# Token-phase input prefetch: loading and splitting x one group earlier, with the ACT and DVE stage order rearranged to suit

A Trainium2 kernel in raw Bass, reviewed for correctness before it was run.

## The reference

~~~python
import numpy as np
import jax
import jax.numpy as jnp
def _softmax(x, axis=-1):
    return jax.nn.softmax(x, axis=axis)
def _gelu(x):
    return jax.nn.gelu(x, approximate=True)
def _silu(x):
    return jax.nn.silu(x)
def _sigmoid(x):
    return jax.nn.sigmoid(x)
def _layernorm(x, axis=-1, eps=1e-05):
    m = jnp.mean(x, axis=axis, keepdims=True)
    v = jnp.var(x, axis=axis, keepdims=True)
    return (x - m) / jnp.sqrt(v + eps)
def _scatter_add(tgt, idx, src, axis=0):
    return tgt.at[idx].add(src)
def _segment_sum(src, seg, n):
    return jax.ops.segment_sum(src, seg, n)
kernel_name = 'mk_vit_tower_d1_tok_img1024_r4_df9e49'
def setup_inputs(seed: int=0):
    np.random.seed(seed)
    _w = jnp.asarray
    def _rec_inputs():
        import jax
        import jax.numpy as jnp
        _rk = jax.random.key(seed)
        x = -0.000356955 + 1 * jax.random.normal(jax.random.fold_in(_rk, 1), (64, 3, 224, 224), jnp.float32)
        return x
    x = _rec_inputs()
    def _L0_tok_setup():
        import jax, jax.numpy as jnp
        import numpy as np
        PATCH = 16
        EMBED = 256
        key = jax.random.key(seed)
        kx, kw = jax.random.split(key, 2)
        x = jax.random.normal(kx, (128, 3, 224, 224), dtype=jnp.float32)
        in_feat = PATCH * PATCH * 3
        W = jax.random.normal(kw, (EMBED, in_feat), dtype=jnp.float32) * 0.02
        b = jnp.zeros((EMBED,), dtype=jnp.float32)
        return {'x': x, 'W': W, 'b': b}
    _L0_tok_all = _L0_tok_setup()
    _L0_tok_in = {k: v for k, v in _L0_tok_all.items() if k in ('W', 'b')}
    del _L0_tok_all
    def _L0_attn_setup():
        import jax, jax.numpy as jnp
        import numpy as np
        INPUT_SIZE = 256
        STATE_SIZE = 256
        OUTPUT_SIZE = 256
        key = jax.random.key(seed)
        ks = jax.random.split(key, 8)
        B, T = (8, 512)
        u = jax.random.normal(ks[0], (B, T, INPUT_SIZE), dtype=jnp.float32)
        log_A = jax.random.normal(ks[1], (STATE_SIZE,), dtype=jnp.float32) * 0.5
        sB = 1.0 / np.sqrt(INPUT_SIZE)
        sC = 1.0 / np.sqrt(STATE_SIZE)
        sD = 1.0 / np.sqrt(INPUT_SIZE)
        W_B = jax.random.uniform(ks[2], (STATE_SIZE, INPUT_SIZE), jnp.float32, -sB, sB)
        b_B = jax.random.uniform(ks[3], (STATE_SIZE,), jnp.float32, -sB, sB)
        W_C = jax.random.uniform(ks[4], (OUTPUT_SIZE, STATE_SIZE), jnp.float32, -sC, sC)
        b_C = jax.random.uniform(ks[5], (OUTPUT_SIZE,), jnp.float32, -sC, sC)
        W_D = jax.random.uniform(ks[6], (OUTPUT_SIZE, INPUT_SIZE), jnp.float32, -sD, sD)
        b_D = jax.random.uniform(ks[7], (OUTPUT_SIZE,), jnp.float32, -sD, sD)
        log_dt = jnp.full((1,), -1.0, dtype=jnp.float32)
        return {'u': u, 'log_A': log_A, 'W_B': W_B, 'b_B': b_B, 'W_C': W_C, 'b_C': b_C, 'W_D': W_D, 'b_D': b_D, 'log_dt': log_dt}
    _L0_attn_all = _L0_attn_setup()
    _L0_attn_in = {k: v for k, v in _L0_attn_all.items() if k in ('log_A', 'W_B', 'b_B', 'W_C', 'b_C', 'W_D', 'b_D', 'log_dt')}
    del _L0_attn_all
    def _L0_ffn_setup():
        import jax, jax.numpy as jnp
        import numpy as np
        D = 256
        H = 4
        HD = D // H
        E = 8
        FF = 1024
        CAP_FACTOR = 1.0
        def _ln(x, g, b, eps=1e-05):
            mu = jnp.mean(x, -1, keepdims=True)
            v = jnp.mean((x - mu) ** 2, -1, keepdims=True)
            return (x - mu) * jax.lax.rsqrt(v + eps) * g + b
        def _mha(x, w, b, ow, ob):
            L, N, _ = x.shape
            qkv = x @ w.T + b
            q, k, v = jnp.split(qkv, 3, axis=-1)
            rh = lambda t: t.reshape(L, N, H, HD).transpose(1, 2, 0, 3)
            q, k, v = (rh(q), rh(k), rh(v))
            scores = jnp.einsum('nhld,nhmd->nhlm', q, k) / np.float32(np.sqrt(HD))
            attn = jax.nn.softmax(scores, axis=-1)
            o = jnp.einsum('nhlm,nhmd->nhld', attn, v).transpose(2, 0, 1, 3).reshape(L, N, D)
            return o @ ow.T + ob
        def _moe(x, wg, w1, b1, w2, b2):
            L, N, _ = x.shape
            S = L * N
            cap = int(CAP_FACTOR * S) // E
            xf = x.reshape(S, D)
            gates = jax.nn.softmax(xf @ wg, axis=-1)
            idx = jnp.argmax(gates, axis=-1)
            mask1 = jax.nn.one_hot(idx, E, dtype=x.dtype)
            loc = jnp.sum((jnp.cumsum(mask1, 0) - 1.0) * mask1, -1).astype(jnp.int32)
            keep = loc < cap
            gate_val = jnp.take_along_axis(gates, idx[:, None], -1)[:, 0]
            slot = jnp.where(keep, idx.astype(jnp.int32) * cap + loc, E * cap)
            disp = jnp.zeros((E * cap, D), x.dtype).at[slot].set(xf, mode='drop')
            disp = disp.reshape(E, cap, D)
            h = jnp.einsum('ecd,edf->ecf', disp, w1) + b1[:, None, :]
            y = (jnp.einsum('ecf,efd->ecd', h, w2) + b2[:, None, :]).reshape(E * cap, D)
            out = jnp.where(keep[:, None], gate_val[:, None] * y[jnp.minimum(slot, E * cap - 1)], 0.0)
            return out.reshape(L, N, D)
        key = jax.random.key(seed)
        ks = jax.random.split(key, 8)
        L, N = (256, 16)
        s = 0.02
        return {'x': jax.random.normal(ks[0], (L, N, D), jnp.float32), 'in_proj_w': jax.random.normal(ks[1], (3 * D, D), jnp.float32) * s, 'in_proj_b': jnp.zeros((3 * D,), jnp.float32), 'out_proj_w': jax.random.normal(ks[2], (D, D), jnp.float32) * s, 'out_proj_b': jnp.zeros((D,), jnp.float32), 'ln1_g': jnp.ones((D,), jnp.float32), 'ln1_b': jnp.zeros((D,), jnp.float32), 'ln2_g': jnp.ones((D,), jnp.float32), 'ln2_b': jnp.zeros((D,), jnp.float32), 'wg': jax.random.normal(ks[3], (D, E), jnp.float32) * s, 'w1': jax.random.normal(ks[4], (E, D, FF), jnp.float32) * s, 'b1': jnp.zeros((E, FF), jnp.float32), 'w2': jax.random.normal(ks[5], (E, FF, D), jnp.float32) * s, 'b2': jnp.zeros((E, D), jnp.float32)}
    _L0_ffn_all = _L0_ffn_setup()
    _L0_ffn_in = {k: v for k, v in _L0_ffn_all.items() if k in ('in_proj_w', 'in_proj_b', 'out_proj_w', 'out_proj_b', 'ln1_g', 'ln1_b', 'ln2_g', 'ln2_b', 'wg', 'w1', 'b1', 'w2', 'b2')}
    del _L0_ffn_all
    return {'x': x, 'L0_tok_W': _L0_tok_in['W'], 'L0_tok_b': _L0_tok_in['b'], 'L0_attn_log_A': _L0_attn_in['log_A'], 'L0_attn_W_B': _L0_attn_in['W_B'], 'L0_attn_b_B': _L0_attn_in['b_B'], 'L0_attn_W_C': _L0_attn_in['W_C'], 'L0_attn_b_C': _L0_attn_in['b_C'], 'L0_attn_W_D': _L0_attn_in['W_D'], 'L0_attn_b_D': _L0_attn_in['b_D'], 'L0_attn_log_dt': _L0_attn_in['log_dt'], 'L0_ffn_in_proj_w': _L0_ffn_in['in_proj_w'], 'L0_ffn_in_proj_b': _L0_ffn_in['in_proj_b'], 'L0_ffn_out_proj_w': _L0_ffn_in['out_proj_w'], 'L0_ffn_out_proj_b': _L0_ffn_in['out_proj_b'], 'L0_ffn_ln1_g': _L0_ffn_in['ln1_g'], 'L0_ffn_ln1_b': _L0_ffn_in['ln1_b'], 'L0_ffn_ln2_g': _L0_ffn_in['ln2_g'], 'L0_ffn_ln2_b': _L0_ffn_in['ln2_b'], 'L0_ffn_wg': _L0_ffn_in['wg'], 'L0_ffn_w1': _L0_ffn_in['w1'], 'L0_ffn_b1': _L0_ffn_in['b1'], 'L0_ffn_w2': _L0_ffn_in['w2'], 'L0_ffn_b2': _L0_ffn_in['b2']}
def reference(x, L0_tok_W, L0_tok_b, L0_attn_log_A, L0_attn_W_B, L0_attn_b_B, L0_attn_W_C, L0_attn_b_C, L0_attn_W_D, L0_attn_b_D, L0_attn_log_dt, L0_ffn_in_proj_w, L0_ffn_in_proj_b, L0_ffn_out_proj_w, L0_ffn_out_proj_b, L0_ffn_ln1_g, L0_ffn_ln1_b, L0_ffn_ln2_g, L0_ffn_ln2_b, L0_ffn_wg, L0_ffn_w1, L0_ffn_b1, L0_ffn_w2, L0_ffn_b2):
    import jax
    import jax.numpy as jnp
    def _L0_tok_ref(x, W, b):
        import jax, jax.numpy as jnp
        import numpy as np
        PATCH = 16
        EMBED = 256
        p = PATCH
        B, C, H, Wd = x.shape
        gh, gw = (H // p, Wd // p)
        patches = x.reshape(B, C, gh, p, gw, p).transpose(0, 1, 2, 4, 3, 5)
        patches = patches.reshape(B, gh * gw, p * p * C)
        return jnp.einsum('bnk,ek->bne', patches, W) + b
    def _L0_attn_ref(u, log_A, W_B, b_B, W_C, b_C, W_D, b_D, log_dt):
        import jax, jax.numpy as jnp
        import numpy as np
        INPUT_SIZE = 256
        STATE_SIZE = 256
        OUTPUT_SIZE = 256
        dt = jnp.exp(log_dt)
        A = -jnp.exp(log_A)
        A_bar = jnp.exp(A * dt)
        Bu = (jnp.einsum('bti,ni->btn', u, W_B) + b_B) * dt
        Bu_t = jnp.swapaxes(Bu, 0, 1)
        def step(x, bu):
            x = A_bar * x + bu
            return (x, x)
        x0 = jnp.zeros((u.shape[0], A_bar.shape[0]), dtype=u.dtype)
        _, xs = jax.lax.scan(step, x0, Bu_t)
        xs = jnp.swapaxes(xs, 0, 1)
        y = jnp.einsum('btn,on->bto', xs, W_C) + b_C + jnp.einsum('bti,oi->bto', u, W_D) + b_D
        return y
    def _L0_ffn_ref(x, in_proj_w, in_proj_b, out_proj_w, out_proj_b, ln1_g, ln1_b, ln2_g, ln2_b, wg, w1, b1, w2, b2):
        import jax, jax.numpy as jnp
        import numpy as np
        D = 256
        H = 4
        HD = D // H
        E = 8
        FF = 1024
        CAP_FACTOR = 1.0
        def _ln(x, g, b, eps=1e-05):
            mu = jnp.mean(x, -1, keepdims=True)
            v = jnp.mean((x - mu) ** 2, -1, keepdims=True)
            return (x - mu) * jax.lax.rsqrt(v + eps) * g + b
        def _mha(x, w, b, ow, ob):
            L, N, _ = x.shape
            qkv = x @ w.T + b
            q, k, v = jnp.split(qkv, 3, axis=-1)
            rh = lambda t: t.reshape(L, N, H, HD).transpose(1, 2, 0, 3)
            q, k, v = (rh(q), rh(k), rh(v))
            scores = jnp.einsum('nhld,nhmd->nhlm', q, k) / np.float32(np.sqrt(HD))
            attn = jax.nn.softmax(scores, axis=-1)
            o = jnp.einsum('nhlm,nhmd->nhld', attn, v).transpose(2, 0, 1, 3).reshape(L, N, D)
            return o @ ow.T + ob
        def _moe(x, wg, w1, b1, w2, b2):
            L, N, _ = x.shape
            S = L * N
            cap = int(CAP_FACTOR * S) // E
            xf = x.reshape(S, D)
            gates = jax.nn.softmax(xf @ wg, axis=-1)
            idx = jnp.argmax(gates, axis=-1)
            mask1 = jax.nn.one_hot(idx, E, dtype=x.dtype)
            loc = jnp.sum((jnp.cumsum(mask1, 0) - 1.0) * mask1, -1).astype(jnp.int32)
            keep = loc < cap
            gate_val = jnp.take_along_axis(gates, idx[:, None], -1)[:, 0]
            slot = jnp.where(keep, idx.astype(jnp.int32) * cap + loc, E * cap)
            disp = jnp.zeros((E * cap, D), x.dtype).at[slot].set(xf, mode='drop')
            disp = disp.reshape(E, cap, D)
            h = jnp.einsum('ecd,edf->ecf', disp, w1) + b1[:, None, :]
            y = (jnp.einsum('ecf,efd->ecd', h, w2) + b2[:, None, :]).reshape(E * cap, D)
            out = jnp.where(keep[:, None], gate_val[:, None] * y[jnp.minimum(slot, E * cap - 1)], 0.0)
            return out.reshape(L, N, D)
        y1 = _ln(x + _mha(x, in_proj_w, in_proj_b, out_proj_w, out_proj_b), ln1_g, ln1_b)
        y2 = _ln(y1 + _moe(y1, wg, w1, b1, w2, b2), ln2_g, ln2_b)
        return y2
    h = _L0_tok_ref(x, L0_tok_W, L0_tok_b)
    h = h + _L0_attn_ref(_layernorm(h, axis=-1), L0_attn_log_A, L0_attn_W_B, L0_attn_b_B, L0_attn_W_C, L0_attn_b_C, L0_attn_W_D, L0_attn_b_D, L0_attn_log_dt)
    h = h + _L0_ffn_ref(_layernorm(h, axis=-1), L0_ffn_in_proj_w, L0_ffn_in_proj_b, L0_ffn_out_proj_w, L0_ffn_out_proj_b, L0_ffn_ln1_g, L0_ffn_ln1_b, L0_ffn_ln2_g, L0_ffn_ln2_b, L0_ffn_wg, L0_ffn_w1, L0_ffn_b1, L0_ffn_w2, L0_ffn_b2)
    return h
_drawn_inputs = setup_inputs
def setup_inputs(seed=0):
    import zlib
    import numpy as np
    out = dict(_drawn_inputs(seed))
    spreads = {'L0_tok_b': (0.0, 0.1),
     'L0_ffn_in_proj_b': (0.0, 0.442),
     'L0_ffn_out_proj_b': (0.0, 0.1),
     'L0_ffn_ln1_g': (1.0, 0.2),
     'L0_ffn_ln1_b': (0.0, 0.1),
     'L0_ffn_ln2_g': (1.0, 0.2),
     'L0_ffn_ln2_b': (0.0, 0.1),
     'L0_ffn_b1': (0.0, 0.8),
     'L0_ffn_b2': (0.0, 0.8)}
    factors = {'L0_ffn_in_proj_w': 4.024, 'L0_ffn_w1': 2.816, 'L0_ffn_w2': 2.695}
    for name, (base, spread) in spreads.items():
        noise = np.random.default_rng([zlib.crc32(name.encode()), seed]).standard_normal(out[name].shape)
        drawn = base * np.exp(spread * noise) if base else spread * noise
        out[name] = jnp.asarray(drawn.astype(out[name].dtype))
    for name, factor in factors.items():
        out[name] = (out[name] * factor).astype(out[name].dtype)
    return out
~~~

## The kernel before

This version passed the check below.

Parts that the change does not touch are left out, as marked.

~~~python
import concourse.bass as bass
from concourse import mybir
from contextlib import ExitStack
F32 = mybir.dt.float32
F32R = mybir.dt.float32r
BF16 = mybir.dt.bfloat16
I32 = mybir.dt.int32
ALU = mybir.AluOpType
ACT = mybir.ActivationFunctionType
AX_X = mybir.AxisListType.X
P = 128
L, N = 64, 196
S = L * N
D = 256
FT = D // P
KP = 768
KT = KP // P
H, HD = 4, 64
HS = HD + 1
NE, FF = 8, 1024
FK = FF // P
CAP = S // NE
EPS = 1e-5
G = 2 * P
NG = S // G
BIN = S + P
BINS = NE * BIN
TILES = 6 * -(-(S // P + NE) // 6)
FOLD = 6
ROW = 2 * D + 2
OFF_GATE, OFF_S = 2 * D, 2 * D + 1
FAR = float(2 * S)
W_TOK = 0
W_B = W_TOK + KT * D
W_C = W_B + FT * D
W_D = W_C + FT * D
W_QKV = W_D + FT * D
W_OUT = W_QKV + FT * 3 * D
WCOLS = W_OUT + FT * D
class At:
    def __init__(self, t, c, u=2):
        self.t, self.c, self.u = t, c, u
    def back(self, s):
        return At(self.t, self.c - s, self.u)
    def n(self):
        return self.c if isinstance(self.t, int) else self.t * self.u + self.c
    def slot(self, r):
        return self.c % r
    def turn(self, r):
        return self.c // r if isinstance(self.t, int) else self.t * (self.u // r) + self.c // r
    def valid(self, count):
        return not isinstance(self.t, int) or 0 <= self.c < count
def wait(eng, sem, value, most=None):
# ... lines 54 to 61 left out
def run(eng, step, first, last, lo, hi, u=2):
    for c in range(first, lo):
        step(At(0, c, u))
    with eng.Fori(0, (hi - lo) // u) as t:
        for c in range(u):
            step(At(t, lo + c, u))
    for c in range(hi, last):
        step(At(0, c, u))
def build(nc, xt, w_tok, b_tok, log_a, w_b, b_b, w_c, b_c, w_d, b_d, log_dt, w_in, b_qk, b_v, w_o, b_o,
          g1, be1, g2, be2, wg, w1t, w2, b2c, out):
    h1_dram = nc.dram_tensor("h1_dram", (S, D), F32, kind="Internal").ap()
    x2_dram = nc.dram_tensor("x2_dram", (S, D), F32, kind="Internal").ap()
    bins = nc.dram_tensor("bins", (BINS + P, ROW), F32, kind="Internal").ap()
    with ExitStack() as ctx:
        def sb(name, shape, dt=F32, c=ctx):
            return c.enter_context(nc.sbuf_tensor(name, shape, dt))
        def sem(name):
            return ctx.enter_context(nc.semaphore(name))
# ... lines 80 to 104 left out
        with ExitStack() as pre:
# ... lines 106 to 116 left out
            ps_bo = pre.enter_context(nc.psum_tensor("ps_bo", [P, D], F32))
# ... lines 118 to 186 left out
                v.tensor_scalar(later_l[:], lcolf[:], partf[:, 2:3], None, ALU.is_gt)
                link(v.tensor_scalar(same_l[:], lcolf[:], partf[:, 2:3], None, ALU.is_equal))
                link(v.tensor_scalar(partf[:, 3:4], partf[:, 1:2], 1.0 - float(L * N), None, ALU.mult))
                link(v.tensor_scalar(s_tab[:], s_tab[:], partf[:, 3:4], None, ALU.add))
                link(v.tensor_scalar(partf[:, 3:4], partf[:, 1:2], -1.0, 1.0, ALU.mult, ALU.add))
                link(v.tensor_scalar(colf[:], colf[:], float(L), None, ALU.is_ge))
                link(v.tensor_scalar(first_n[:], colf[:], partf[:, 3:4], None, ALU.mult))
                link(v.tensor_tensor(first_n[:], first_n[:], same_l[:], ALU.mult))
                dve.wait_ge(c_in_sem, 14 * 16)
                link(v.tensor_tensor(r_bcd, r_bcd, r_bd, ALU.add))
                link(v.tensor_copy(bvb[:], c_bv.unsqueeze(2).to_broadcast([P, FT, P])))
                v.engine_nop().then_inc(bo_ready, 1)
                dve.wait_ge(dt_col, 2)
                v.tensor_scalar(c_bbdt, c_bb, c_dt, None, ALU.mult)
                v.tensor_scalar(c_a, c_a, c_dt, -1.0, ALU.mult, ALU.mult).then_inc(a_arg, 1)
                dve.wait_ge(act_own, 1)
                link(v.tensor_copy(decay[:], c_a.unsqueeze(2).to_broadcast([P, FT, G + N])))
                link(v.memset(decay[:, :, 0:G + N:N], 0.0))
                dve.wait_ge(bo_done, 1)
                link(v.tensor_tensor(r_bo, r_bo, ps_bo[:], ALU.add))
                dve.wait_ge(hi_done, 1)
                link(v.tensor_tensor(wl[:], wf[:], wh[:].bitcast(F32), ALU.subtract))
        def product(out_ps, pairs):
            terms = [(a, b) for (ah, al), (bh, bl) in pairs for a, b in ((ah, bh), (ah, bl), (al, bh))]
            for i, (a, b) in enumerate(terms):
                last = nc.tensor.matmul(out_ps, a, b, start=(i == 0), stop=(i == len(terms) - 1))
            return last
        def both(a, b, *idx):
            return a[idx], b[idx]
        with ExitStack() as pa:
            def pb(name, shape):
                return pa.enter_context(nc.psum_tensor(name, shape, F32))
            xf = sb("xf", [P, 2, KT * G], F32, pa)
            xh, xl = sb("xh", [P, 2, KT * G], F32R, pa), sb("xl", [P, 2, KT * G], F32R, pa)
            h = sb("h", [P, 2, 2, D], F32, pa)
            hb = sb("hb", [P, 3, 2, D], F32, pa)
            u = sb("u", [P, 2, 2, D], F32, pa)
            uh, ul = sb("uh", [P, 2, FT * G], F32R, pa), sb("ul", [P, 2, FT * G], F32R, pa)
            bu = sb("bu", [P, 2, FT, G], F32, pa)
            xs = sb("xs", [P, 2, FT, G], F32, pa)
            sh, sl = sb("sh", [P, 2, FT * G], F32R, pa), sb("sl", [P, 2, FT * G], F32R, pa)
            h1o = sb("h1o", [P, 2, 2, D], F32, pa)
            x2o = sb("x2o", [P, 2, 2, D], F32, pa)
            stats, st_x = sb("stats_a", [P, 2, 6], F32, pa), sb("stats_x", [P, 2, 6], F32, pa)
            mv, mv_x = sb("mv_a", [P, 2, 2], F32, pa), sb("mv_xa", [P, 2, 2], F32, pa)
            nrm, nrm_x = sb("nrm_a", [P, 3, 2], F32, pa), sb("nrm_x", [P, 3, 2], F32, pa)
            h1b = sb("h1b", [P, 2, 2, D], F32, pa)
            w1s = sb("w1s", [P, FK * D], F32, pa)
            w2s = sb("w2s", [P, FK * D + FK], F32, pa)
            ps_h = [pb(f"ps_h{i}", [P, D]) for i in range(2)]
            ps_t = pb("ps_t", [P, FT * G])
            ps_b = pb("ps_b", [P, FT * G])
            ps_y = [pb(f"ps_y{i}", [P, 2 * D]) for i in range(2)]
            ps_f = pb("ps_f", [P, FT * D])
            ps_fb = pb("ps_fb", [1, D])
            x_loaded = [sem(f"x_loaded{i}") for i in range(2)]
            h1_stored = [sem(f"h1_stored{i}") for i in range(2)]
            x2_stored = [sem(f"x2_stored{i}") for i in range(2)]
            x_st, x_mv, x_sd, x_rs, x_nm, x2_done = (sem("a_x2" + s) for s in ("st", "mv", "sd", "rs", "nm", ""))
            sd_done, rs_done, nm_done = (sem("a_" + s) for s in ("sd_done", "rs_done", "nm_done"))
            (x_hi, x_lo, tok_done, h_done, st_done, mv_done, u_done, ut_done, u_hi, u_lo, bu_ps, bu_done,
             scan_done, s_hi, s_lo, y_done, hb_done, h1_done) = (sem("a_" + s) for s in (
                 "x_hi", "x_lo", "tok_done", "h_done", "stats_done", "meanvar_done", "u_done",
                 "uT_done", "u_hi", "u_lo", "bu_ps", "bu_done", "scan_done", "s_hi", "s_lo", "y_done", "hb_done",
                 "h1_done"))
            w1_loaded, w2_loaded, fold_ps, fold_out, fb_ps, fb_out, fb_in = (sem(s) for s in (
                "w1_loaded", "w2_loaded", "fold_ps", "fold_out", "fold_bias_ps", "fold_bias_out",
                "fold_bias_loaded"))
            h1b_done = sem("a_h1b_done")
            blk = pa.enter_context(nc.Block())
            h1_grp, x2_grp = (t.rearrange("(g s p) d -> g p s d", s=2, p=P) for t in (h1_dram, x2_dram))
            @blk.sync
            def _(sp):
                def load(m):
                    wait(sp, x_hi, m.n() - 1)
                    wait(sp, x_lo, m.n() * 2 - 2)
                    sp.dma_start(xf[:, m.slot(2), :], xt[m.n()]).then_inc(x_loaded[m.slot(2)], 16)
                def store(m):
                    wait(sp, h1b_done, m.n() + 1)
                    sp.dma_start(h1_grp[m.n()], h1b[:, m.slot(2)]).then_inc(h1_stored[m.slot(2)], 16)
                    wait(sp, x2_done, m.n() * 2 + 2)
                    sp.dma_start(x2_grp[m.n()], x2o[:, m.slot(2)]).then_inc(x2_stored[m.slot(2)], 16)
                load(At(0, 0))
                load(At(0, 1))
                sp.dma_start(b12[:], b2c).then_inc(fb_in, 16)
                sp.dma_start(w1s[:], w1t[0]).then_inc(w1_loaded, 16)
                sp.dma_start(w2s[:], w2[0]).then_inc(w2_loaded, 16)
                def next_expert(k):
                    if k.slot(FOLD) == 4:
                        wait(sp, fold_ps, k.turn(FOLD) + 1)
                        sp.dma_start(w1s[:], w1t[k.turn(FOLD) + 1]).then_inc(w1_loaded, 16)
                    elif k.slot(FOLD) == 5:
                        wait(sp, fb_ps, k.turn(FOLD) + 1)
                        sp.dma_start(w2s[:], w2[k.turn(FOLD) + 1]).then_inc(w2_loaded, 16)
                def step(k):
                    if k.valid(FOLD * (NE - 1)):
                        next_expert(k)
                    if k.back(-2).valid(NG):
                        load(k.back(-2))
                    if k.back(4).valid(NG):
                        store(k.back(4))
                run(sp, step, 0, NG + 4, 6, 42, FOLD)
                for i in range(2):
                    sp.wait_ge(h1_stored[i], 16 * ((NG + 1 - i) // 2))
                    sp.wait_ge(x2_stored[i], 16 * ((NG + 1 - i) // 2))
            @blk.scalar
            def _(act):
                def split_x(m):
                    p = m.slot(2)
                    wait(act, x_loaded[p], (m.turn(2) + 1) * 16)
                    wait(act, tok_done, m.n() * 2 - 2)
                    nc.scalar.activation(xh[:, p, :], xf[:, p, :], ACT.Copy).then_inc(x_hi, 1)
                def split_u(m):
                    wait(act, ut_done, m.n() + 1)
                    wait(act, y_done, m.n() - 1)
                    nc.scalar.activation(uh[:, m.slot(2), :], ps_t[:], ACT.Copy).then_inc(u_hi, 1)
                def inputs(m):
                    wait(act, bu_ps, m.n() + 1)
                    wait(act, scan_done, m.n() * 2 - 2)
                    for t in range(FT):
                        nc.scalar.activation(bu[:, m.slot(2), t, :], ps_b[:, t * G:(t + 1) * G], ACT.Identity,
                                             bias=c_bbdt[:, t:t + 1], scale=c_dt).then_inc(bu_done, 1)
                def split_s(m):
                    wait(act, scan_done, m.n() * 2 + 2)
                    wait(act, y_done, m.n() - 1)
                    nc.scalar.activation(sh[:, m.slot(2), :], xs[:, m.slot(2)].rearrange("p t g -> p (t g)"),
                                         ACT.Copy).then_inc(s_hi, 1)
                def dev_h(m, s):
                    wait(act, mv_done, m.n() * 2 + s + 1)
                    nc.scalar.activation(nrm[:, 0, s:s + 1], mv[:, s, 1:2], ACT.Sqrt, bias=c_eps[:]).then_inc(sd_done, 1)
                def norm_u(m, s):
                    p = m.slot(2)
                    wait(act, nm_done, m.n() * 2 + s + 1)
                    wait(act, ut_done, m.n() - 1)
                    nc.scalar.activation(u[:, p, s, :], h[:, p, s, :], ACT.Identity, bias=nrm[:, 2, s:s + 1],
                                         scale=nrm[:, 1, s:s + 1]).then_inc(u_done, 1)
                def dev_x(m):
                    wait(act, x_mv, m.n() * 2 + 2)
                    nc.scalar.activation(nrm_x[:, 0, :], mv_x[:, :, 1], ACT.Sqrt, bias=c_eps[:]).then_inc(x_sd, 1)
                def norm_x(m):
                    p = m.slot(2)
                    wait(act, x_nm, m.n() + 1)
                    wait(act, x2_stored[p], m.turn(2) * 16)
                    for s in range(2):
                        nc.scalar.activation(x2o[:, p, s, :], h1o[:, p, s, :], ACT.Identity, bias=nrm_x[:, 2, s:s + 1],
                                             scale=nrm_x[:, 1, s:s + 1]).then_inc(x2_done, 1)
                split_x(At(0, 0))
                def step(k):
                    for m, stage in ((k.back(3), inputs), (k.back(4), dev_x), (k.back(-1), split_x),
                                     (k.back(3), split_s), (k.back(4), norm_x), (k, lambda m: dev_h(m, 0)),
                                     (k.back(1), split_u), (k, lambda m: norm_u(m, 0)),
                                     (k, lambda m: dev_h(m, 1)), (k, lambda m: norm_u(m, 1))):
                        if m.valid(NG):
                            stage(m)
                    if k.slot(FOLD) == 3 and k.valid(FOLD * NE):
                        e = k.turn(FOLD)
                        wait(act, fold_ps, e + 1)
                        nc.scalar.activation(w12[:, bass.ds(e, 1), :].rearrange("p a d -> p (a d)"), ps_f[:],
                                             ACT.Copy).then_inc(fold_out, 1)
                run(act, step, 0, NG + 4, 6, 48, FOLD)
            @blk.gpsimd
            def _(pool):
                def add_bias(m):
                    p = m.slot(2)
                    wait(pool, h_done, m.n() * 2 + 2)
                    wait(pool, h1_done, m.n() - 2)
                    nc.gpsimd.tensor_tensor(hb[:, m.slot(3)], h[:, p], r_bcd.unsqueeze(1).to_broadcast([P, 2, D]),
                                            ALU.add).then_inc(hb_done, 1)
                def add_out(m):
                    p = m.slot(2)
                    wait(pool, h1_done, m.n() + 1)
                    wait(pool, h1_stored[p], m.turn(2) * 16)
                    nc.gpsimd.tensor_tensor(h1b[:, p], h1o[:, p], r_be2.unsqueeze(1).to_broadcast([P, 2, D]),
                                            ALU.add).then_inc(h1b_done, 1)
                def step(k):
                    if k.valid(NG):
                        add_bias(k)
                    if k.back(3).valid(NG):
                        add_out(k.back(3))
                run(pool, step, 0, NG + 3, 6, 48, FOLD)
            @blk.vector
            def _(dve):
                v = nc.vector
                def split_x(m, half):
                    p, c = m.slot(2), slice(half * KT * G // 2, (half + 1) * KT * G // 2)
                    wait(dve, x_hi, m.n() + 1)
                    wait(dve, tok_done, m.n() * 2 - 2)
                    v.tensor_tensor(xl[:, p, c], xf[:, p, c], xh[:, p, c].bitcast(F32), ALU.subtract).then_inc(x_lo, 1)
                def split_u(m):
                    p = m.slot(2)
                    wait(dve, u_hi, m.n() + 1)
                    wait(dve, y_done, m.n() - 1)
                    v.tensor_tensor(ul[:, p, :], ps_t[:], uh[:, p, :].bitcast(F32), ALU.subtract).then_inc(u_lo, 1)
                def scan(m, t):
                    p = m.slot(2)
                    wait(dve, bu_done, m.n() * 2 + 1 + t)
                    wait(dve, s_hi, m.n() - 1)
                    wait(dve, scan_done, m.n() * 2 - 1 + t)
                    first = isinstance(m.t, int) and m.c == 0
                    v.tensor_tensor_scan(xs[:, p, t, :], decay[:, t, bass.ds(m.n() * G % N, G)], bu[:, p, t, :],
                                         0.0 if first else xs[:, 1 - p, t, G - 1:G],
                                         ALU.mult, ALU.add).then_inc(scan_done, 1)
                def split_s(m):
                    p = m.slot(2)
                    wait(dve, s_hi, m.n() + 1)
                    wait(dve, y_done, m.n() - 1)
                    v.tensor_tensor(sl[:, p, :], xs[:, p].rearrange("p t g -> p (t g)"), sh[:, p, :].bitcast(F32),
                                    ALU.subtract).then_inc(s_lo, 1)
                def hidden(m, s):
                    p, n = m.slot(2), m.n() * 2 + s + 1
                    if s == 0:
                        wait(dve, hb_done, m.n() - 1)
                    wait(dve, u_done, m.n() * 2 - 2)
                    wait(dve, tok_done, n)
                    v.tensor_tensor(h[:, p, s, :], ps_h[s][:], r_btok, ALU.add).then_inc(h_done, 1)
                def stats_h(m, s):
                    wait(dve, h_done, m.n() * 2 + s + 1)
                    v.bn_stats(stats[:, s, :], h[:, m.slot(2), s, :]).then_inc(st_done, 1)
                def mean_h(m, s):
                    wait(dve, st_done, m.n() * 2 + s + 1)
                    wait(dve, u_done, m.n() * 2 - 2)
                    apart(dve, passed["dve"])
                    v.bn_aggr(mv[:, s, :], stats[:, s, :]).then_inc(mv_done, 1)
                def scale_h(m, s):
                    n = m.n() * 2 + s + 1
                    wait(dve, sd_done, n)
                    wait(dve, u_done, n - 2)
                    v.reciprocal(nrm[:, 1, s:s + 1], nrm[:, 0, s:s + 1]).then_inc(rs_done, 1)
                def shift_h(m, s):
                    wait(dve, rs_done, m.n() * 2 + s + 1)
                    v.scalar_tensor_tensor(nrm[:, 2, s:s + 1], mv[:, s, 0:1], -1.0, nrm[:, 1, s:s + 1], ALU.mult,
                                           ALU.mult).then_inc(nm_done, 1)
                def residual(m):
                    p = m.slot(2)
                    wait(dve, y_done, m.n() + 1)
                    wait(dve, hb_done, m.n() + 1)
                    wait(dve, h1b_done, m.n() - 1)
                    wait(dve, x2_done, m.n() * 2 - 2)
                    v.tensor_tensor(h1o[:, p], ps_y[p][:].rearrange("p (s d) -> p s d", s=2), hb[:, m.slot(3)],
                                    ALU.add).then_inc(h1_done, 1)
                def stats_x(m):
                    wait(dve, h1_done, m.n() + 1)
                    for s in range(2):
                        v.bn_stats(st_x[:, s, :], h1o[:, m.slot(2), s, :]).then_inc(x_st, 1)
                def mean_x(m):
                    wait(dve, x_st, m.n() * 2 + 2)
                    wait(dve, x2_done, m.n() * 2)
                    apart(dve, passed["dve"])
                    for s in range(2):
                        v.bn_aggr(mv_x[:, s, :], st_x[:, s, :]).then_inc(x_mv, 1)
                def scale_x(m):
                    wait(dve, x_sd, m.n() + 1)
                    v.reciprocal(nrm_x[:, 1, :], nrm_x[:, 0, :]).then_inc(x_rs, 1)
                def shift_x(m):
                    wait(dve, x_rs, m.n() + 1)
                    v.scalar_tensor_tensor(nrm_x[:, 2, :], mv_x[:, :, 0], -1.0, nrm_x[:, 1, :], ALU.mult,
                                           ALU.mult).then_inc(x_nm, 1)
                def of(stage, i):
                    return lambda m: stage(m, i)
                for half in range(2):
                    split_x(At(0, 0), half)
                def step(k):
                    for m, stage in ((k.back(3), of(scan, 0)), (k.back(3), of(scan, 1)), (k.back(4), scale_x),
                                     (k, of(hidden, 0)), (k.back(4), shift_x), (k.back(3), split_s),
                                     (k, of(stats_h, 0)), (k.back(-1), of(split_x, 0)), (k, of(mean_h, 0)),
                                     (k.back(-1), of(split_x, 1)), (k, of(hidden, 1)), (k, of(scale_h, 0)),
                                     (k, of(stats_h, 1)), (k, of(shift_h, 0)), (k.back(1), split_u),
                                     (k, of(mean_h, 1)), (k.back(3), residual), (k, of(scale_h, 1)),
                                     (k.back(3), stats_x), (k, of(shift_h, 1)), (k.back(3), mean_x)):
                        if m.valid(NG):
                            stage(m)
                    if k.slot(FOLD) == 5 and k.valid(FOLD * NE):
                        e = k.turn(FOLD)
                        wait(dve, fb_ps, e + 1)
                        if isinstance(k.t, int):
                            dve.wait_ge(fb_in, 16)
                        row = b12[0:1, bass.ds(e, 1), :].rearrange("p a d -> p (a d)")
                        v.tensor_tensor(row, ps_fb[:], row, ALU.add).then_inc(fb_out, 1)
                run(dve, step, 0, NG + 4, 6, 48, FOLD)
            @blk.tensor
            def _(pe):
                def tokens(m, s):
                    p = m.slot(2)
                    if s == 0:
                        wait(pe, x_lo, m.n() * 2 + 2)
                    wait(pe, h_done, m.n() * 2 + s - 1)
                    last = product(ps_h[s][:],
                                   [(both(xh, xl, slice(None), p, slice(t * G + s * P, t * G + (s + 1) * P)),
                                     both(wh, wl, slice(None), slice(W_TOK + t * D, W_TOK + (t + 1) * D)))
                                    for t in range(KT)])
                    last.then_inc(tok_done, 1)
                def turn_u(m):
                    p = m.slot(2)
                    wait(pe, u_done, m.n() * 2 + 2)
                    wait(pe, u_lo, m.n())
                    for s in range(2):
                        for t in range(FT):
                            last = nc.tensor.transpose(ps_t[:, t * G + s * P:t * G + (s + 1) * P],
                                                       u[:, p, s, t * P:(t + 1) * P], ident[:])
                    last.then_inc(ut_done, 1)
                def inputs(m):
                    p = m.slot(2)
                    wait(pe, u_lo, m.n() + 1)
                    wait(pe, bu_done, m.n() * 2)
                    for o in range(FT):
                        last = product(ps_b[:, o * G:(o + 1) * G],
                                       [(both(wh, wl, slice(None), slice(W_B + t * D + o * P, W_B + t * D + (o + 1) * P)),
                                         both(uh, ul, slice(None), p, slice(t * G, (t + 1) * G))) for t in range(FT)])
                    last.then_inc(bu_ps, 1)
                def outputs(m):
                    p = m.slot(2)
                    wait(pe, s_lo, m.n() + 1)
                    wait(pe, h1_done, m.n() - 1)
                    for s in range(2):
                        last = product(ps_y[p][:, s * D:(s + 1) * D],
                                       [(both(a, b, slice(None), p, slice(t * G + s * P, t * G + (s + 1) * P)),
                                         both(wh, wl, slice(None), slice(w + t * D, w + (t + 1) * D)))
                                        for a, b, w in ((uh, ul, W_D), (sh, sl, W_C)) for t in range(FT)])
                    last.then_inc(y_done, 1)
                def fold(k):
                    e, c = k.turn(FOLD), k.slot(FOLD) // 2
                    if k.slot(FOLD) == 0:
                        wait(pe, w1_loaded, (e + 1) * 16)
                        wait(pe, w2_loaded, (e + 1) * 16)
                        wait(pe, fold_out, e)
                    if k.slot(FOLD) == 4:
                        wait(pe, fb_out, e)
                        if isinstance(k.t, int):
                            pe.wait_ge(fb_in, 16)
                    if k.slot(FOLD) in (0, 2):
                        for f in range(FK):
                            last = nc.tensor.matmul(ps_f[:, c * D:(c + 1) * D], w1s[:, f * D + c * P:f * D + (c + 1) * P],
                                                    w2s[:, f * D:(f + 1) * D], start=(f == 0), stop=(f == FK - 1))
                        if c == 1:
                            last.then_inc(fold_ps, 1)
                    if k.slot(FOLD) == 4:
                        for f in range(FK):
                            last = nc.tensor.matmul(ps_fb[:], w2s[:, FK * D + f:FK * D + f + 1], w2s[:, f * D:(f + 1) * D],
                                                    start=(f == 0), stop=(f == FK - 1))
                        last.then_inc(fb_ps, 1)
                def step(k):
                    if k.valid(NG):
                        tokens(k, 0)
                        tokens(k, 1)
                    if k.back(1).valid(NG):
                        turn_u(k.back(1))
                    if k.back(3).valid(NG):
                        outputs(k.back(3))
                    if k.valid(FOLD * NE):
                        fold(k)
                    if k.back(2).valid(NG):
                        inputs(k.back(2))
                run(pe, step, 0, NG + 3, 6, 48, FOLD)
        with ExitStack() as pb_:
            def pb(name, shape):
                return pb_.enter_context(nc.psum_tensor(name, shape, F32))
# ... lines 543 to 579 left out
            Q = {s: sem("b_" + s) for s in names}
# ... lines 581 to 583 left out
            def _(sp):
                def load(m):
                    p = m.slot(2)
                    wait(sp, Q["x2T"], m.n() - 1)
# ... lines 588 to 590 left out
                def load_row(m):
                    p = m.slot(2)
                    wait(sp, scattered[p], m.turn(2) * 32)
                    for t in range(2):
                        sp.dma_start(rows[t * L:(t + 1) * L, p, :, D:2 * D], h1_tok[t, m.n()]).then_inc(r_loaded[p], 16)
                load(At(0, 0))
                load(At(0, 1))
                def step(k):
                    if k.back(-2).valid(NG):
                        load(k.back(-2))
                    if k.back(2).valid(NG):
                        load_row(k.back(2))
                run(sp, step, 0, NG + 2, 6, 46)
            @blk.scalar
            def _(act):
                A = nc.scalar.activation
# ... lines 607 to 652 left out
                def step(k):
                    for m, stage in ((k.back(1), exps), (k, v_out), (k.back(2), o_hi),
                                     (k, lambda m: qk_out(m, "q_ps", q, 0, "q_out")), (k.back(3), y1t_out),
                                     (k, lambda m: qk_out(m, "k_ps", kk, FT, "k_out")), (k.back(3), e_log),
                                     (k.back(1), et_out), (k.back(-1), x_hi), (k.back(2), z_norm)):
                        if m.valid(NG):
                            stage(m)
                run(act, step, -1, NG + 4, 6, 48)
            @blk.gpsimd
            def _(pool):
# ... lines 663 to 699 left out
                def step(k):
                    for m, stage in ((k.back(4), count), (k.back(1), add_bias), (k.back(4), send), (k.back(2), rstd)):
                        if m.valid(NG):
                            stage(m)
                run(pool, step, 0, NG + 4, 6, 48)
                for i in range(2):
                    pool.wait_ge(scattered[i], 32 * ((NG + 1 - i) // 2))
            @blk.vector
            def _(dve):
# ... lines 709 to 727 left out
                def o_norm(m):
# ... lines 729 to 733 left out
                    v.tensor_tensor(o[:], av[:, :, :, 0:HD], rinv[:].unsqueeze(3).to_broadcast([P, 2, H, HD]),
                                    ALU.mult).then_inc(Q["o"], 1)
                def residual(m):
                    p = m.slot(2)
                    wait(dve, Q["out_ps"], m.n() + 1)
# ... lines 739 to 789 left out
                def step(k):
                    for m, stage in ((k.back(2), o_norm), (k.back(3), y1), (k.back(2), o_lo), (k.back(4), place),
                                     (k.back(3), route), (k.back(2), residual), (k.back(-1), x_lo),
                                     (k.back(2), shift), (k, softmax)):
                        if m.valid(NG):
                            stage(m)
                run(dve, step, -1, NG + 4, 6, 48)
            @blk.tensor
            def _(pe):
# ... lines 799 to 853 left out
                def turn_x(m):
                    p = m.slot(2)
                    wait(pe, x_loaded[p], (m.turn(2) + 1) * 32)
                    wait(pe, Q["k_out"], m.n() * 2)
                    turn(b_2, lambda s, t: x2[:, p, s, t * P:(t + 1) * P], 0).then_inc(Q["x2T"], 1)
                def scores(m):
                    wait(pe, Q["q_out"], m.n() * 2 + 2)
# ... lines 861 to 891 left out
                def turn_y(m):
                    wait(pe, Q["y1"], m.n() + 1)
                    wait(pe, Q["z"], m.n() + 1)
                    p = m.slot(2)
                    turn(b_0, lambda s, t: rows[:, p, s, t * P:(t + 1) * P], 0).then_inc(Q["y1T_ps"], 1)
                def turn_o(m):
                    wait(pe, Q["o"], m.n() + 1)
                    of = o[:].rearrange("p s h d -> p s (h d)")
                    turn(b_2, lambda s, t: of[:, s, t * P:(t + 1) * P], 0).then_inc(Q["oT"], 1)
                def step(k):
                    for m, stage in ((k, values), (k.back(2), turn_o), (k, queries), (k.back(3), turn_y), (k, keys),
                                     (k.back(3), gate), (k.back(2), project), (k.back(1), turn_e),
                                     (k.back(-1), turn_x), (k, scores), (k.back(3), rank), (k.back(1), attend)):
                        if m.valid(NG):
                            stage(m)
                run(pe, step, -1, NG + 4, 6, 48)
        with ExitStack() as pc:
            def pb(name, shape):
                return pc.enter_context(nc.psum_tensor(name, shape, F32))
            J = 2 * NG
# ... lines 912 to 954 left out
            def _(sp):
# ... lines 956 to 961 left out
                sp.wait_ge(tab_ready, 1)
                def load(k):
                    r = sp.value_load(tab_r[0:1, bass.ds(k.n(), 1)], min_val=0, max_val=BINS)
                    wait(sp, res_s, k.n() - 5)
                    wait(sp, idx_s, k.n() - 5)
                    sp.dma_start(row[:, k.slot(6), :], bins[bass.ds(r, P), :]).then_inc(loaded[k.slot(6)], 16)
                run(sp, load, 0, TILES, 12, TILES - 6, 6)
            @blk.scalar
            def _(act):
# ... lines 971 to 979 left out
                def step(k):
                    for m, stage in ((k, y_out), (k.back(1), dev)):
                        if m.valid(TILES):
                            stage(m)
                run(act, step, 0, TILES + 1, 12, TILES - 6, 6)
            @blk.gpsimd
# ... lines 986 to 1005 left out
            def _(dve):
# ... lines 1007 to 1054 left out
                def keep(k):
# ... lines 1056 to 1058 left out
                    v.tensor_scalar(gk[:, p:p + 1], row[:, b, OFF_S:OFF_S + 1], tile_thr[:, bass.ds(k.n(), 1)],
                                    row[:, b, OFF_GATE:OFF_GATE + 1], ALU.is_lt, ALU.mult).then_inc(gk_s, 1)
                def residual(k):
                    p = k.slot(2)
                    wait(dve, mm_ps, k.n() + 1)
# ... lines 1064 to 1092 left out
                def step(k):
                    for m, stage in ((k, keep), (k.back(1), centre), (k, residual), (k.back(1), scale), (k, stats),
                                     (k.back(1), finish), (k, mean)):
                        if m.valid(TILES):
                            stage(m)
                run(dve, step, 0, TILES + 1, 12, TILES - 6, 6)
            @blk.tensor
            def _(pe):
# ... lines 1101 to 1130 left out
                def step(k):
                    for m, stage in ((k, turn_y), (k.back(1), expert)):
                        if m.valid(TILES):
                            stage(m)
                run(pe, step, 0, TILES + 1, 12, TILES - 6, 6)
def kernel(**inputs):
    import numpy as np
    import concourse.bacc as bacc
    from concourse.bass_utils import run_bass_kernel_spmd
    a = {k: np.asarray(v) for k, v in inputs.items()}
    def blocks(w, width):
        t = w.T.reshape(-1, 128, width)
# ... lines 1143 to 1165 left out
    for name, v in arrays.items():
        arrays[name] = np.ascontiguousarray(v)
        given[name] = nc.dram_tensor(name, v.shape, mybir.dt.from_np(v.dtype), kind="ExternalInput").ap()
    out = nc.dram_tensor("out", (S, D), F32, kind="ExternalOutput").ap()
# ... lines 1170 to 1173 left out
~~~

## The change

The first phase splits each 256-row input group into high and low parts before the token matmul. The change moves the load and both halves of the split one group further ahead, so the tensor engine finds its operands ready at the start of a step. Groups 0 and 1 are split in the prologue, and step k then loads group k+3 and splits group k+2. The split is moved later within the ACT and DVE steps, off the normalisation chain, and the neighbouring small DVE operations are interleaved to hide their latencies.

~~~diff
--- before.py
+++ after.py
@@ -270,8 +270,9 @@
                 load(At(0, 1))
                 sp.dma_start(b12[:], b2c).then_inc(fb_in, 16)
                 sp.dma_start(w1s[:], w1t[0]).then_inc(w1_loaded, 16)
                 sp.dma_start(w2s[:], w2[0]).then_inc(w2_loaded, 16)
+                load(At(0, 2))
                 def next_expert(k):
                     if k.slot(FOLD) == 4:
                         wait(sp, fold_ps, k.turn(FOLD) + 1)
                         sp.dma_start(w1s[:], w1t[k.turn(FOLD) + 1]).then_inc(w1_loaded, 16)
@@ -280,10 +281,10 @@
                         sp.dma_start(w2s[:], w2[k.turn(FOLD) + 1]).then_inc(w2_loaded, 16)
                 def step(k):
                     if k.valid(FOLD * (NE - 1)):
                         next_expert(k)
-                    if k.back(-2).valid(NG):
-                        load(k.back(-2))
+                    if k.back(-3).valid(NG):
+                        load(k.back(-3))
                     if k.back(4).valid(NG):
                         store(k.back(4))
                 run(sp, step, 0, NG + 4, 6, 42, FOLD)
                 for i in range(2):
@@ -330,13 +331,14 @@
                     for s in range(2):
                         nc.scalar.activation(x2o[:, p, s, :], h1o[:, p, s, :], ACT.Identity, bias=nrm_x[:, 2, s:s + 1],
                                              scale=nrm_x[:, 1, s:s + 1]).then_inc(x2_done, 1)
                 split_x(At(0, 0))
-                def step(k):
-                    for m, stage in ((k.back(3), inputs), (k.back(4), dev_x), (k.back(-1), split_x),
-                                     (k.back(3), split_s), (k.back(4), norm_x), (k, lambda m: dev_h(m, 0)),
-                                     (k.back(1), split_u), (k, lambda m: norm_u(m, 0)),
-                                     (k, lambda m: dev_h(m, 1)), (k, lambda m: norm_u(m, 1))):
+                split_x(At(0, 1))
+                def step(k):
+                    for m, stage in ((k.back(3), inputs), (k.back(4), dev_x), (k.back(3), split_s),
+                                     (k.back(4), norm_x), (k, lambda m: dev_h(m, 0)), (k.back(1), split_u),
+                                     (k, lambda m: norm_u(m, 0)), (k, lambda m: dev_h(m, 1)),
+                                     (k.back(-2), split_x), (k, lambda m: norm_u(m, 1))):
                         if m.valid(NG):
                             stage(m)
                     if k.slot(FOLD) == 3 and k.valid(FOLD * NE):
                         e = k.turn(FOLD)
@@ -442,18 +444,19 @@
                     v.scalar_tensor_tensor(nrm_x[:, 2, :], mv_x[:, :, 0], -1.0, nrm_x[:, 1, :], ALU.mult,
                                            ALU.mult).then_inc(x_nm, 1)
                 def of(stage, i):
                     return lambda m: stage(m, i)
-                for half in range(2):
-                    split_x(At(0, 0), half)
+                for c in range(2):
+                    for half in range(2):
+                        split_x(At(0, c), half)
                 def step(k):
                     for m, stage in ((k.back(3), of(scan, 0)), (k.back(3), of(scan, 1)), (k.back(4), scale_x),
                                      (k, of(hidden, 0)), (k.back(4), shift_x), (k.back(3), split_s),
-                                     (k, of(stats_h, 0)), (k.back(-1), of(split_x, 0)), (k, of(mean_h, 0)),
-                                     (k.back(-1), of(split_x, 1)), (k, of(hidden, 1)), (k, of(scale_h, 0)),
-                                     (k, of(stats_h, 1)), (k, of(shift_h, 0)), (k.back(1), split_u),
-                                     (k, of(mean_h, 1)), (k.back(3), residual), (k, of(scale_h, 1)),
-                                     (k.back(3), stats_x), (k, of(shift_h, 1)), (k.back(3), mean_x)):
+                                     (k, of(stats_h, 0)), (k, of(hidden, 1)), (k, of(mean_h, 0)),
+                                     (k, of(stats_h, 1)), (k, of(scale_h, 0)), (k.back(1), split_u),
+                                     (k, of(shift_h, 0)), (k, of(mean_h, 1)), (k.back(-2), of(split_x, 0)),
+                                     (k, of(scale_h, 1)), (k.back(3), residual), (k, of(shift_h, 1)),
+                                     (k.back(3), stats_x), (k.back(-2), of(split_x, 1)), (k.back(3), mean_x)):
                         if m.valid(NG):
                             stage(m)
                     if k.slot(FOLD) == 5 and k.valid(FOLD * NE):
                         e = k.turn(FOLD)
~~~

## The check

The check is the build for the chip, then a run in the instruction-level simulator with its race detector on. The run must end, and the outputs must be finite and agree with the reference within bounds. The ways it can end:

A. it passes
B. a data race: two accesses to the same memory (SBUF, PSUM or DRAM) that nothing orders, a PSUM bank conflict among them
C. a semaphore race: a wait that different increments can meet, or an increment or clear that is not ordered with a wait and can change what the wait sees
D. deadlock or hang: instructions wait on each other for ever, whether the build finds the cycle, the simulator stops, or the run times out
E. NaN or inf turns up in an output or on the way
F. wrong values: finite, but they differ from the reference by more than the check allows
G. a read of memory that was never written or still holds another tile's data, or an access out of bounds
H. the build refuses the kernel: no space, an operand or instruction that the hardware rules do not allow, or a check of the builder such as low-precision accumulation
I. the chip stops the program with an error

## The review, before the run

**Constants.** S = 64·196 = 12544, G = 256 and NG = 49, so the valid groups are 0 to 48. FOLD = 6 and FOLD·NE = 48.

**Ring reuse at the new distance.**
- `xf`: `load(m)` waits `x_hi` ≥ m−1 and `x_lo` ≥ 2m−2, so split(m−2) has finished on both engines. Safe.
- `xh`/`xl`: `split_x(m)` waits `tok_done` ≥ 2m−2, so both halves of tokens(m−2) are done. For m = k+2 that is tokens(k). ACT reaches the split after `dev_h(k,1)` and DVE after `mean_h(k,1)`, and both already depend on tokens(k,1). Safe, with no cycle.
- DVE reads `xf` after `x_hi`, which ACT raises only after `x_loaded`. Safe.
- Two buffers are enough: group k+2 replaces group k, which has been consumed.

**SP order.** Load(k+2) is issued in SP step k−1, behind store(k−6) and `next_expert(k-1)`. The store needs ACT step k−2. The expert waits need PE fold work at least one step older. Neither depends on split(k+2). Prologue loads 0, 1, 2 followed by k+3 from k = 0 give every group once.

**DVE reorder.**
- `split_u(k-1)` now precedes `shift_h(k,0)`. ACT's `split_u` precedes `norm_u(k,0)`, so there is no cycle.
- `scale_h`, `shift_h` and `mean_h` keep their `sd_done`, `rs_done`, `st_done` and `u_done` waits.
- `stats[:, s]` is rewritten only after the earlier `mean_h` was seen through `sd_done`. Safe.

**Loop bounds.** This is the least trusted place. `valid` is `not isinstance(self.t, int) or 0 <= self.c < count`, so inside `Fori` every stage counts as valid. Only the `lo` and `hi` given to `run` protect the range.
- SP: `run(sp, step, 0, NG + 4, 6, 42, FOLD)`. The loop covers k = 6..41, so the largest looped load is 44. The static tail stops at 48. Safe.
- ACT and DVE still use `run(..., 0, NG + 4, 6, 48, FOLD)`: seven trips, k = 6..47. With the old `k.back(-1)` the last looped split was m = 48, which exists. With `k.back(-2)` it is m = 49, which does not.

On the last trip t = 6 and c = 11. `back(-2)` gives c = 13, so n = 36 + 13 = 49, `slot(2)` = 1 and `turn(2)` = 18 + 6 = 24. ACT therefore executes `wait(act, x_loaded[p], (m.turn(2) + 1) * 16)` as `x_loaded[1]` ≥ 400.

The odd groups are 1, 3, …, 47, which is 24 loads, so the semaphore ends at 384. SP filters load(49) out statically, and nothing else increments it. The call passes no `most`, so nothing visible caps the value.

ACT stops there, before `norm_u(47,1)`. DVE at k = 47 waits `x_hi` ≥ 50, but only 49 splits (0..48) ever run, so it stops too. PE then stalls: `turn_u(47)` needs `u_done` = 96, which needs `norm_u(47,1)`. SP waits for `x2_done` values that do not come, and the phase cannot finish.

**Other outcomes.**
- Groups before this trip are ordered as above, so a race report first is unlikely.
- Slot 1 is in bounds, so there is no address fault.
- Arithmetic and shapes are unchanged, so no wrong value or NaN precedes the stall.
- A safe form lowers the ACT and DVE `hi` to 42, so that the static tail filters m = 49. At 42 the `k.valid(FOLD * NE)` folds are still handled statically.

Chances: A 2%, B 2%, C 1%, D 92%, E 0.5%, F 1%, G 0.5%, H 0.5%, I 0.5%.

Forecast: D

## The result

The version deadlocked.

~~~text
DeadlockException: Deadlock detected!
simulate(): machine quiescent with 6 timeline(s) still parked — deadlock:
  core 0 I-1096: parked on SemWait { wait: SyncWait { sync_type: semaphore, id: 145, ant_name: Some("a_h1_done"), wait_mode: sem_ge_reg, wait_value: None, wait_reg: Some("Pool_tmp_1060") }, receive_overhead_ns: 35 }
  core 0 I-3264: parked on SemWait { wait: SyncWait { sync_type: semaphore, id: 134, ant_name: Some("a_u_done"), wait_mode: sem_ge_imm, wait_value: Some(96), wait_reg: None }, receive_overhead_ns: 12 }
  core 0 I-437: parked on SemWait { wait: SyncWait { sync_type: semaphore, id: 153, ant_name: Some("a_h1b_done"), wait_mode: sem_ge_imm, wait_value: Some(45), wait_reg: None }, receive_overhead_ns: 0 }
  core 0 I-8666: parked on SemWait { wait: SyncWait { sync_type: semaphore, id: 114, ant_name: Some("x_loaded1"), wait_mode: sem_ge_reg, wait_value: None, wait_reg: Some("Activation_tmp_850") }, receive_overhead_ns: 4 }
  core 0 I-8676: parked on DeviceAcquire { device: Engine { engine: Pool, component: WAIT_STAGE }, role: OTHER, parts: DeviceParts { mask: 65535, mode: 0 } }
  core 0 I-8699: parked on SemWait { wait: SyncWait { sync_type: semaphore, id: 128, ant_name: Some("a_x_hi"), wait_mode: sem_ge_reg, wait_value: None, wait_reg: Some("DVE_tmp_1993") }, receive_overhead_ns: 11 }
  The program has branches, so an instruction said to be still to come may never run.
  Core 0: ACT is stuck at I-8666 (FusedRegOps, just before kernel.py:299): x_loaded1 (Sem114) is 384 and must be >= 400. Everything found on this core that adds to it has run; SP I-416 (DMACopy, kernel.py:263) is the last in program order.
  Core 0: SP is stuck at I-437 (DMACopy, kernel.py:266): a_h1b_done (Sem153) is 44 and must be >= 45. PL I-1029 (TensorTensor, kernel.py:361) adds 1 on each pass of its loop, and PL is stuck in that loop at I-1096; 9 more instructions would add to it.
  Core 0: PL is stuck at I-1096 (TensorTensor, kernel.py:355): a_h1_done (Sem145) is 44 and must be >= 45. DVE I-1523 (TensorTensor, kernel.py:427) adds 1 on each pass of its loop, and DVE is stuck in that loop at I-8699; 9 more instructions would add to it.
  Core 0: DVE is stuck at I-8699 (FusedRegOps, just before kernel.py:376): a_x_hi (Sem128) is 49 and must be >= 50. ACT I-656 (Activation, kernel.py:299) adds 1 on each pass of its loop, and ACT is stuck in that loop at I-8666; 5 more instructions would add to it.
[cut]
~~~

## The repair

A later version passed the same check. Against the failing version:

~~~diff
--- before.py
+++ after.py
@@ -339,19 +339,19 @@
                                      (k, lambda m: norm_u(m, 0)), (k, lambda m: dev_h(m, 1)),
                                      (k.back(-2), split_x), (k, lambda m: norm_u(m, 1))):
                         if m.valid(NG):
                             stage(m)
                     if k.slot(FOLD) == 3 and k.valid(FOLD * NE):
                         e = k.turn(FOLD)
                         wait(act, fold_ps, e + 1)
                         nc.scalar.activation(w12[:, bass.ds(e, 1), :].rearrange("p a d -> p (a d)"), ps_f[:],
                                              ACT.Copy).then_inc(fold_out, 1)
-                run(act, step, 0, NG + 4, 6, 48, FOLD)
+                run(act, step, 0, NG + 4, 6, 42, FOLD)
             @blk.gpsimd
             def _(pool):
                 def add_bias(m):
                     p = m.slot(2)
                     wait(pool, h_done, m.n() * 2 + 2)
                     wait(pool, h1_done, m.n() - 2)
                     nc.gpsimd.tensor_tensor(hb[:, m.slot(3)], h[:, p], r_bcd.unsqueeze(1).to_broadcast([P, 2, D]),
                                             ALU.add).then_inc(hb_done, 1)
                 def add_out(m):
@@ -459,19 +459,19 @@
                         if m.valid(NG):
                             stage(m)
                     if k.slot(FOLD) == 5 and k.valid(FOLD * NE):
                         e = k.turn(FOLD)
                         wait(dve, fb_ps, e + 1)
                         if isinstance(k.t, int):
                             dve.wait_ge(fb_in, 16)
                         row = b12[0:1, bass.ds(e, 1), :].rearrange("p a d -> p (a d)")
                         v.tensor_tensor(row, ps_fb[:], row, ALU.add).then_inc(fb_out, 1)
-                run(dve, step, 0, NG + 4, 6, 48, FOLD)
+                run(dve, step, 0, NG + 4, 6, 42, FOLD)
             @blk.tensor
             def _(pe):
                 def tokens(m, s):
                     p = m.slot(2)
                     if s == 0:
                         wait(pe, x_lo, m.n() * 2 + 2)
                     wait(pe, h_done, m.n() * 2 + s - 1)
                     last = product(ps_h[s][:],
                                    [(both(xh, xl, slice(None), p, slice(t * G + s * P, t * G + (s + 1) * P)),
~~~

## Which parts matter

Each of these was run through the same check:

- only the part of the repair at lines 348 to 348 (from `run(act, step, 0, NG + 4, 6, 48, FOLD)`) of the failing version: deadlocked, as before
- only the part of the repair at lines 468 to 468 (from `run(dve, step, 0, NG + 4, 6, 48, FOLD)`) of the failing version: deadlocked, as before

## Why

**Cause.** In `valid`, `return not isinstance(self.t, int) or 0 <= self.c < count` is true for every `At` whose `t` is a loop variable. Inside `Fori`, then, only the `lo` and `hi` passed to `run` keep a stage in range. The change moved the split from `k.back(-1)` to `k.back(-2)` on ACT and DVE but left both calls at `run(act, step, 0, NG + 4, 6, 48, FOLD)` and `run(dve, step, 0, NG + 4, 6, 48, FOLD)`. Those loops make seven trips, covering k = 6 to 47. The last looped split was group 48. It is now group 49, and with NG = 49 the groups end at 48.

**ACT.** In the step, `split_x` stands after `dev_h(m, 1)` and before `norm_u(m, 1)`. On the last trip t = 6 and c = 11, so the split gets c = 13, slot 1 and `turn(2)` = 18 + 6 = 24. Its wait asks `x_loaded1` for (24 + 1)·16 = 400. SP loops only to 42, and its unrolled tail drops group 49 through `valid`. The odd groups 1 to 47 are 24 loads, which give 384. The tool reports 384 against 400, with everything that adds to the semaphore already run. This is no cycle: ACT waits for a load that no instruction makes.

**The engines behind it.**
- DVE's first split half stands after `mean_h(m, 1)` and before `residual`. On the same trip it wants `x_hi` ≥ 50. The splits of groups 0 to 48 give 49.
- `residual(44)` stands behind that split, so `h1_done` stays at 44.
- Pool reaches `add_bias(47)`, ahead of `add_out(44)`, and wants `h1_done` ≥ 45. `h1b_done` therefore also stays at 44.
- SP, in its unrolled tail, reaches `store(44)`, which wants `h1b_done` ≥ 45.
- PE, in its own tail at k = 48, reaches `turn_u(47)` and wants `u_done` ≥ 96. ACT had run `norm_u(47,0)` but not `norm_u(47,1)`, which by the code leaves 95.

**Repair.** Both `hi` values become 42. The loops then make six trips, k = 6 to 41, and the largest looped split is group 43. The remaining steps are unrolled with an integer `t`. There `valid` keeps group 48 at k = 46 and drops group 49 at k = 47. The last expert fold is not lost: `k.valid(FOLD * NE)` still admits ACT's copy at k = 45 and DVE's bias step at k = 47, both with e = 7. This cures the fault, since the non-existent group is no longer asked for.

Both lines are needed, and the runs of the parts decide it: either alone deadlocked. By the code, with only ACT repaired, DVE still asks `x_hi` for 50. With only DVE repaired, ACT still asks `x_loaded1` for 400. The tool text of those two runs is not printed, so which engine stuck first there is inference.

The reordering of the DVE and ACT stages, the second prologue split and the SP load distance all remain in the passing version, so none of them is at fault. The parked `I-8676`, on Pool's wait stage, is not explained further by what is printed.

## On a chip

The fault would hang a chip as well: ACT would wait for `x_loaded1` to reach 400, and no instruction raises it past 384. This rests on the code and on the Trainium skill's page "Debugging Trainium Hangs", which names unsatisfiable semaphore waits as a cause of kernel hangs; no chip run is shown.

## The review in hindsight

The forecast was right. The deciding step was to read `valid` as always true inside `Fori` and then work out the last trip: t = 6, c = 11, group 49, `x_loaded[1]` ≥ 400 against 24 loads, or 384. The tool printed those two numbers, and also the predicted `x_hi` of 49 against 50 and `u_done` of 96. The proposed `hi` of 42 on both engines is the repair that passed.

One consequence was wrong. The review wrote "SP waits for `x2_done` values that do not come". SP in fact stopped one wait earlier in `store`, on `h1b_done` ≥ 45. DVE's `residual` comes after its first split half in the new order, so `residual(44)` never runs and Pool's `add_bias(47)`, which needs `h1_done` ≥ 45, blocks ahead of `add_out(44)`. Following `h1_done` through Pool would have shown this. It does not affect the cause or the letter.

## What to carry to other kernels

When a software-pipeline stage is moved to look further ahead, recompute the largest index it reaches on the last trip of the dynamic loop, separately for every engine that runs it. A validity test that can only judge constant indices does not protect the looped part, so check that the loop's upper bound still keeps that largest index in range, and lower it where it does not. Producer and consumer engines must agree on which groups exist, though their loop bounds may differ (Pool's and PE's loops still end at 48 in the passing version): here SP never loaded group 49 while ACT's and DVE's loops asked for it, and correcting only one of those two loops still deadlocked.
